# A change to a kernel

A Trainium2 kernel in raw Bass. Each change is traced through the code before it is run; then its result is given, and at the end why.

## The inputs

From the reference program:

~~~python
kernel_name = 'mk_flamingo_gated_d1_seqx_r8_3669c9'
~~~

The reference program's inputs, by name, type and shape:

~~~text
x: float32 [32, 128, 128]
ctx_1024: float32 [32, 120, 128]
mask_SxS2_ik0: int32 [128, 120]
g_xattn: float32 [1]
g_ffn: float32 [1]
L0_xattn_Wq: float32 [128, 128]
L0_xattn_bq: float32 [128]
L0_xattn_Wk: float32 [128, 128]
L0_xattn_bk: float32 [128]
L0_xattn_Wv: float32 [128, 128]
L0_xattn_bv: float32 [128]
L0_xattn_Wo: float32 [128, 128]
L0_xattn_bo: float32 [128]
L0_ffn_gate_w: float32 [128, 8]
L0_ffn_gate_b: float32 [8]
L0_ffn_w1: float32 [8, 128, 512]
L0_ffn_b1: float32 [8, 512]
L0_ffn_w2: float32 [8, 512, 128]
L0_ffn_b2: float32 [8, 128]
~~~

## The kernel

This version passes the check below. Parts that the changes do not touch are left out, as marked.

~~~python
from contextlib import ExitStack
import concourse.bass as bass
from concourse import mybir
F32 = mybir.dt.float32
F32R = mybir.dt.float32r
I32 = mybir.dt.int32
U32 = mybir.dt.uint32
ALU = mybir.AluOpType
ACT = mybir.ActivationFunctionType
AX_X = mybir.AxisListType.X
B, LQ, D = 32, 128, 128
LK = 120
# ... lines 13 to 16 left out
NG = B // GB
HG = 4
NHG = NH // HG
NP = GB * NHG
TOK = GB * LQ
KEYS = GB * LK
# ... lines 23 to 27 left out
FIRST = ("C", "K", "Z", "Q", "V")
# ... lines 29 to 33 left out
TH = TS // 128
# ... lines 35 to 40 left out
NPH = len(NTB)
# ... lines 42 to 45 left out
W_B1 = FF + NC * D
W_B2 = W_B1 + NC
WROW = W_B2 + D
NW = 6
NZ = 6
ROUTE_1, ROUTE = 4, 17
R_COUNT = 10
R_POS = 13
NTAB = 12
ZW, Z_TOK, Z_EXP = D + 4, D, D + 1
NYO = 10
NDP = NYO + 6
TRASH = 2 + NDP * TS
UB = GB // 2
# ... lines 60 to 65 stand in the diff
OPENING = ((-2, (0, 1)), (-1, (2,)))
CA = NC // TH
PAIRS = 4
DRAIN_PAIRS = {32: 4, 33: 3, 34: 2, 35: 3, 36: 2, 37: 2}
NEVER = 10 ** 6
def tile_order():
    pairs = NTB[NB - 1]
    run = -(-pairs // ((SINGLES + 1) // 2))
# ... lines 74 to 89 left out
def round_plan():
    subs, k, j = {}, B, 0
# ... lines 92 to 97 left out
OPEN = B - 1
# ... lines 99 to 106 left out
FIRST_SUB = min(PLAN, default=B)
LAST_U = min(NHG * (FIRST_SUB - 1) + 1, NHG * B - 1)
# ... lines 109 to 123 left out
def send_plan():
    plan, sent = {}, 0
    for i in range(NH2 + TH):
        most = (i % 4 == 1) if i in BESIDE else 1 if i <= max(BESIDE) else 1 + (i % 3 == 0)
        made = max(i - TH + 1, 0)
        n = made - sent if i == NH2 + TH - 1 else min(most, made - sent)
# ... lines 130 to 140 left out
def entries_of(k):
    G, p = divmod(k, GB)
    found = []
    for one in EXTRAS[p]:
        F = G + one[1] if one else -1
        if one and (0 < F if one[0] in FIRST else 0 <= F) and F < NG:
            found.append((one[0], F))
        else:
            found.append(None)
    if p == 1 and not found[0] and 0 <= G - 2 < NG:
        found[0] = ("RANK", G - 2)
    return found
def riding(F):
    return ("RANK", F) not in ENTRY
def entry_order():
    order = [(name, 0) for name in FIRST]
    for k in range(NR):
        order += [key for key in entries_of(k) if key]
# ... lines 159 to 161 left out
    G, p = divmod(k + 1, GB)
# ... lines 163 to 165 left out
def wait(eng, sem, value):
    if value > 0:
        eng.wait_ge(sem, value)
def build(nc, x, ctx, mask, g_x, g_f, wq, bq, wk, bk, wv, bv, wo, bo, gate_w, gate_b, w1, b1, w2, b2,
          ident, sel, iota, hmask, out):
    with ExitStack() as es:
        def sb(name, shape, dt=F32):
            return es.enter_context(nc.sbuf_tensor(name, shape, dt))
        def ps(name):
            return es.enter_context(nc.psum_tensor(name, [128, 512], F32))
        def sem(name):
            return es.enter_context(nc.semaphore(name))
        zs = nc.dram_tensor("zs", [ROWS, ZW], F32, kind="Internal").ap()
        res = nc.dram_tensor("res", [TRASH + 2 * B * LQ, D], F32, kind="Internal").ap()
        wpk = nc.dram_tensor("wpk", [NE, 128, WROW], F32, kind="Internal").ap()
        b2d = nc.dram_tensor("b2d", [NE, D], F32, kind="Internal").ap()
# ... lines 182 to 188 stand in the diff
        tok_i = sb("tok_i", [128, B], I32)
        tokf = sb("tokf", [128, B])
        tri_i = sb("tri_i", [128, 128], I32)
        tri = sb("tri", [128, 128], F32R)
        zero = sb("zero", [128, ZROW])
        one_f = sb("one_f", [128, 128])
        jt = sb("jt", [128, NJ])
        odd8 = sb("odd8", [128, NE])
        ones = sb("ones", [128, 128], F32R)
        ebase = sb("ebase", [128, NE])
# ... lines 199 to 205 stand in the diff
        gf = sb("gf", [128, 1])
        tx = sb("tx", [128, 1])
        tf = sb("tf", [128, 1])
        wq_sb = sb("wq_sb", [128, NHG, 32])
        wk_sb = sb("wk_sb", [128, NHG, 32])
        bq_raw = sb("bq_raw", [128, NHG])
        bk_raw = sb("bk_raw", [128, NHG])
        bqn = sb("bqn", [128, 1])
        bkn = sb("bkn", [128, 1])
        wv_sb = sb("wv_sb", [128, D])
        bv_sb = sb("bv_sb", [128, 1])
        bvb = sb("bvb", [128, 128])
        wo_sb = sb("wo_sb", [128, D])
        bo_sb = sb("bo_sb", [128, D])
# ... lines 220 to 222 left out
        b2t = sb("b2t", [NE, D])
# ... lines 224 to 230 left out
        rstd2 = sb("rstd2", [128, 2, GB])
        z1 = sb("z1", [128, GB, D])
        z2 = sb("z2", [128, 2, GB, ZW])
        z1T = sb("z1T", [128, TOK])
        cT = sb("cT", [128, KEYS])
        Q = sb("Q", [128, 2, TOK])
        Kb = sb("Kb", [128, 2, HG, KEYS])
# ... lines 238 to 245 stand in the diff
        xb = sb("xb", [128, GB, D])
        z2T = sb("z2T", [128, TOK])
        gs = sb("gs", [128, GB, NE])
        tot = sb("tot", [128, NE])
        top = sb("top", [128, GB, 8])
        idx = sb("idx", [128, GB, 8], U32)
        idxf = sb("idxf", [128, GB, 2])
# ... lines 253 to 259 left out
        CU = sb("CU", [128, B + 1, NE], F32R)
# ... lines 261 to 271 left out
        first = sb("first", [128, NPH])
# ... lines 273 to 280 left out
        tab = sb("tab", [128, NPH, 2, NTM], I32)
        wbuf = sb("wbuf", [128, NW, WROW])
        zin = sb("zin", [128, NZ, TH, ZW])
        zT = sb("zT", [128, 2, TS])
        H = sb("H", [128, 2, NC, TS])
        yo = sb("yo", [128, NYO, TH, D])
        dpos = sb("dpos", [128, NDP, TH], U32)
# ... lines 288 to 294 stand in the diff
        Eb = ps("E")
        Ob = ps("O")
        Ub = ps("U")
        in_begin = sem("in_begin")
        in_id = sem("in_id")
        in_first = sem("in_first")
        in_mask = sem("in_mask")
        in_wv = sem("in_wv")
        in_const = sem("in_const")
# ... lines 304 to 308 left out
        zs_clear = sem("zs_clear")
        out_done = sem("out_done")
        prep_dve = sem("prep_dve")
        prep_pool = sem("prep_pool")
        tanh_done = sem("tanh_done")
        const_done = sem("const_done")
        bvo_ready = sem("bvo_ready")
# ... lines 316 to 322 stand in the diff
        max_done = sem("max_done")
        t_ready = sem("t_ready")
        pt_act = sem("pt_act")
        pt_dve = sem("pt_dve")
        pv_done = sem("pv_done")
        kb_done = sem("kb_done")
        kb_first = sem("kb_first")
# ... lines 330 to 353 left out
        yg_in = [sem(f"yg_in{r}") for r in range(NYG)]
# ... lines 355 to 359 left out
        N_CONST = 16 * 9
        N_WPK = 16 * (NE + 3)
        X_PARTS = ((GB, 2 * GB), (2 * GB, B))
        C_PARTS = ((0, GB), (GB, 2 * GB), (2 * GB, B))
# ... lines 364 to 367 left out
        def bank(*key):
            return Sb[ENTRY[key]] if ENTRY[key] < NHG else Eb
        def ranked(eng, F):
            if riding(F):
                eng.wait_ge(rank_read, sum(1 for f in range(F + 1) if riding(f)))
            else:
                freed(eng, "RANK", F)
        def ready(eng, *key):
            eng.wait_ge(e_ready, ENTRY[key] + 1)
        def freed(eng, *key):
            eng.wait_ge(e_free, ENTRY[key] + 1)
# ... lines 379 to 383 left out
        def t_bank(n):
            return Ub if in_u(n) else Tb
        def u_bank(a):
            return Tb if late_u(a) else Ub
        def y_bank(m):
            return Sb[m % 2]
        def sent(r, n):
            return 16 * sum(halves(m) for m in range(r, n, NYO))
        def stored(eng):
            for r in range(NYO):
                wait(eng, y_out[r], sent(r, NT))
# ... lines 395 to 400 left out
        def unit_x(u):
            return X[:, u * UB:(u + 1) * UB, :]
        @block.sync
        def _(sp):
            sp.dma_start(X[:, 0:GB, :], x[0:GB].rearrange("b q d -> q b d")).then_inc(in_begin, 16)
            sp.dma_start(I[:], ident).then_inc(in_id, 16)
# ... lines 407 to 413 left out
            for dst, src in ((gx, g_x), (gf, g_f), (bo_sb, bo), (bg_sb, gate_b), (iota_sb, iota)):
                sp.dma_start(dst[:], src.partition_broadcast(128)).then_inc(in_const, 16)
            for dst, src in ((wo_sb[:], wo), (bv_sb[:], bv), (wg_sb[:], gate_w), (b2_sb[:], b2)):
                sp.dma_start(dst, src).then_inc(in_const, 16)
# ... lines 418 to 422 left out
            sp.dma_start(zs.rearrange("(p n r) d -> p n (r d)", p=128, r=ZROW // ZW),
                         zero[:].unsqueeze(1).broadcast_to((128, ROWS // 128 * ZW // ZROW, ZROW))).then_inc(zs_clear, 16)
# ... lines 425 to 435 left out
            def load_w(n):
                ph, i = TILES[n]
                wait(sp, yo_done, HALF0[max(n - NW + 1, 0)])
# ... lines 439 to 453 left out
            def load_results(u):
                if u >= NYG:
                    sp.wait_ge(comb_done, u - NYG + 1)
                sp.dma_start(yg[:, u % NYG, :, :, :].rearrange("p i k d -> p (i k) d"),
                             res[TRASH:].rearrange("(p c) d -> p c d", p=LQ)[:, 2 * UB * u:2 * UB * (u + 1), :]
                             ).then_inc(yg_in[u % NYG], 16)
            def result(u):
                sp.wait_ge(comb_done, u + 1)
                sp.dma_start(out[u * UB:(u + 1) * UB].rearrange("b q d -> q b d"), unit_x(u)).then_inc(out_done, 16)
# ... lines 463 to 474 left out
            for u in range(NU):
                load_results(u)
                if u >= NYG - 1:
                    result(u - NYG + 1)
            for u in range(NU - NYG + 1, NU):
# ... lines 480 to 482 left out
        def _(pe):
            mm = nc.tensor.matmul
            def entry(*key):
                if ENTRY[key] >= len(FIRST):
                    pe.wait_ge(e_free, ENTRY[key])
                return bank(*key)
            def z_entry(G):
                a = entry("Z", G)
                pe.wait_ge(z1_done, G + 1)
                for i in range(GB):
                    last = nc.tensor.transpose(a[:, i * LQ:(i + 1) * LQ], z1[:, i, :], I[:])
                last.then_inc(e_ready, 1)
            def c_entry(G):
                a = entry("C", G)
                pe.wait_ge(in_ctx[min(G, 2)], 16)
                for i in range(GB):
                    last = nc.tensor.transpose(a[:, i * LK:(i + 1) * LK], ctx_sb[:, G * GB + i, :], I[0:LK, 0:LK])
                last.then_inc(e_ready, 1)
            def k_entry(G):
                a = entry("K", G)
                freed(pe, "C", G)
                mm(a[:, 0:KEYS], wk_sb[:].rearrange("p g r -> p (g r)"), cT[:], start=True, stop=True).then_inc(e_ready, 1)
            def q_entry(G):
                a = entry("Q", G)
                freed(pe, "Z", G)
                mm(a[:], wq_sb[:].rearrange("p g r -> p (g r)"), z1T[:], start=True, stop=True).then_inc(e_ready, 1)
            def v_entry(G):
                a = entry("V", G)
                freed(pe, "C", G)
# ... lines 512 to 540 stand in the diff
                copied(pe, NHG * k + 1)
                copied(pe, NHG * k + NHG - 1)
                if i == 0:
                    freed(pe, "V", G)
                pe.wait_ge(o_free, k + 1)
                for g in range(NHG):
                    for j in range(HG):
                        mm(Ob[32 * j:32 * j + 32, 0:LQ], Vm[:, G % 2, i * HG + j, 32 * g:32 * g + 32],
                           PT[:, (NHG * k + g) % NPT, j * LQ:(j + 1) * LQ],
                           start=(g == 0), stop=(g == NHG - 1), tile_position=(0, 32 * j))
            def sums(k):
                for g in range(NHG):
                    for j in range(HG):
                        last = mm(Ob[32 * j:32 * j + 32, LQ:2 * LQ], oneV[:, g, :],
                                  PT[:, (NHG * k + g) % NPT, j * LQ:(j + 1) * LQ],
                                  start=(g == 0), stop=(g == NHG - 1), tile_position=(0, 32 * j))
                F = rank_with(k)
                if F is not None:
                    last = ranks(F, Ob[:, 2 * LQ:512])
                last.then_inc(pv_done, 1)
            def proj_entry(G):
                a = entry("PROJ", G)
                pe.wait_ge(o_free, at(G, GB, GB) + 1)
                for i in range(GB):
                    last = mm(a[:, i * D:(i + 1) * D], OT[:, G % 2, i * LQ:(i + 1) * LQ], wo_sb[:], start=True, stop=True)
                last.then_inc(e_ready, 1)
            def z2_entry(F):
                a = entry("Z2", F)
                pe.wait_ge(z2_done, F + 1)
                for i in range(GB):
                    last = nc.tensor.transpose(a[:, i * LQ:(i + 1) * LQ], z2[:, F % 2, i, 0:D], I[:])
                last.then_inc(e_ready, 1)
            def gate_entry(F):
                a = entry("GATE", F)
                freed(pe, "Z2", F)
                for i in range(GB):
                    last = mm(a[:, i * NE:(i + 1) * NE], z2T[:, i * LQ:(i + 1) * LQ], wg_sb[:], start=True, stop=True)
                last.then_inc(e_ready, 1)
            def ranks(F, a):
                c0 = F * GB
                pe.wait_ge(route_step, at(F, ROUTE, R_COUNT))
                mm(a[:, 0:GB * NE], tri[:], Mh[:].rearrange("p i e -> p (i e)"), start=True, stop=False)
                last = mm(a[:, 0:GB * NE], ones[:], CU[:, c0:c0 + GB, :].rearrange("p i e -> p (i e)"), start=False,
                          stop=True)
                if F + 1 in LAST:
                    last = mm(a[:, GB * NE:(GB + 1) * NE], ones[:], CU[:, c0 + GB, :], start=True, stop=True)
                return last
# ... lines 588 to 590 left out
            entries = {"Z": z_entry, "C": c_entry, "K": k_entry, "Q": q_entry, "V": v_entry, "PROJ": proj_entry,
                       "Z2": z2_entry, "GATE": gate_entry, "RANK": rank_entry}
            def first_product(a):
# ... lines 594 to 598 left out
                elif late_u(a):
                    copied(pe, NHG * B - 1)
# ... lines 601 to 604 left out
                for c, h in enumerate(chunks(a)):
                    last = mm(u_bank(a)[:, c * w:(c + 1) * w], wbuf[:, n % NW, h * 128:(h + 1) * 128],
                              rows, start=True, stop=True)
                last.then_inc(u_ready, 1)
            def y_step(i):
                m = STEP[i]
                y = y_bank(m)
                if m >= 2:
# ... lines 613 to 619 stand in the diff
                    pe.wait_ge(h_done, H_THROUGH[HALF0[n + 1] - 1])
                    for c in range(NC):
                        last = mm(y[:, 2 * 128:3 * 128], H[:, q // 2 % 2, c, h_part(q)],
                                  wbuf[:, n % NW, FF + c * D:FF + (c + 1) * D], start=(c == 0), stop=(c == NC - 1))
                for q in rows_in(i):
                    n, h = HALF[q]
                    c0 = 3 if i != OPENING[0][0] else 2 + q % 2
                    pe.wait_ge(z_in[n % NZ], 16 * (n // NZ + 1))
                    last = nc.tensor.transpose(y[:, c0 * 128:(c0 + 1) * 128], zin[:, n % NZ, h, 0:D], I[:])
                last.then_inc(y_ready, 1)
            def pair(keys):
                for j in keys:
                    i, q = divmod(j, 2)
                    if q == 1:
                        y_step(i)
                    elif i < NH2:
                        first_product(i)
            def round_(k):
# ... lines 638 to 662 stand in the diff
            pe.wait_ge(in_id, 16)
            c_entry(0)
# ... lines 665 to 676 stand in the diff
            pe.wait_ge(in_const, N_CONST)
            nc.tensor.transpose(Ob[0:NE, D:2 * D], b2_sb[:], I[:]).then_inc(b2p_ready, 1)
            for k in range(NR):
                round_(k)
            pair(range(PLANNED, SUBS))
        @block.scalar
# ... lines 683 to 694 stand in the diff
                nc.scalar.copy(PT[:, n % NPT, :], t_bank(n)[0:LK, :]).then_inc(pt_act, 1)
            def evict(name, G):
                key = (name, G)
                a = bank(*key)
                if name == "Z":
                    ready(act, *key)
                    nc.scalar.copy(z1T[:], a[:]).then_inc(e_free, 1)
                elif name == "V":
                    ready(act, *key)
                    if G == 0:
                        act.wait_ge(const_done, 3)
                    nc.scalar.copy(Vm[:, G % 2, :, :].rearrange("p b (g c) -> p (b g) c", g=NHG)[:, :, 0:DK],
                                   a[0:LK, :].rearrange("p (h d) -> p h d", d=DK)).then_inc(e_free, 1)
                elif name == "C":
                    ready(act, *key)
                    nc.scalar.copy(cT[:], a[:, 0:KEYS]).then_inc(e_free, 1)
                elif name == "K":
                    ready(act, *key)
                    wait(act, kb_done, G)
                    nc.scalar.activation(Kt[:], a[:, 0:KEYS], ACT.Identity, bias=bkn[:, 0:1]).then_inc(e_free, 1)
                elif name == "Z2":
                    ready(act, *key)
                    nc.scalar.copy(z2T[:], a[:]).then_inc(e_free, 1)
                elif name == "Q":
                    ready(act, *key)
                    nc.scalar.activation(Q[:, G % 2, :], a[:], ACT.Identity, bias=bqn[:, 0:1]).then_inc(e_free, 1)
            def hidden(a):
# ... lines 722 to 727 left out
                for c, h in enumerate(chunks(a)):
                    half = H[:, a // 2 % 2, h, :] if halves(n) == TH else H[:, a // 2 % 2, h, h_part(a)]
                    nc.scalar.activation(half, u_bank(a)[:, c * w:(c + 1) * w], ACT.Relu,
                                         bias=wbuf[:, n % NW, W_B1 + h:W_B1 + h + 1]).then_inc(h_done, 1)
            def pair(keys):
                for j in keys:
                    if j % 2 == 0 and j // 2 < NH2:
                        hidden(j // 2)
            def round_(k):
# ... lines 737 to 749 stand in the diff
                    nc.scalar.activation(tx[:], gx[:], ACT.Tanh).then_inc(tanh_done, 1)
                    nc.scalar.activation(tf[:], gf[:], ACT.Tanh).then_inc(tanh_done, 1)
                    act.wait_ge(b2p_ready, 1)
                    nc.scalar.copy(b2t[:], Ob[0:NE, D:2 * D]).then_inc(b2t_done, 1)
                if k < B:
                    exps(NHG * k + 2)
# ... lines 756 to 773 stand in the diff
            for k in range(NR):
                round_(k)
            pair(range(PLANNED, SUBS))
            for u in range(NU):
                act.wait_ge(yg_in[u % NYG], 16 * (u // NYG + 1))
                for i in range(u * UB, (u + 1) * UB):
                    G, r = divmod(i, GB)
                    second = yg[:, u % NYG, i % UB, 1, :]
                    ins = nc.scalar.activation(second, second, ACT.Copy, scale=pw[:, G, 1, r:r + 1])
                ins.then_inc(weighed, 1)
        @block.gpsimd
        def _(pool):
            def rstd(mv, r, done, G):
                nc.gpsimd.tensor_tensor(r[:, 0, :], mv[:, :, 1], eps4[:], ALU.add).then_inc(done, 1)
                pool.wait_ge(done, at(G, 2, 1))
                nc.gpsimd.tensor_tensor(r[:, 1, :], r[:, 0, :], mhalf4[:], ALU.pow).then_inc(done, 1)
            def normalise(dst, G, mv, r, done, r_done, batches=range(GB)):
                pool.wait_ge(r_done, at(G, 2, 2))
                for i in batches:
                    ins = nc.gpsimd.tensor_scalar(dst[:, i, :], batch_x(G, i), mv[:, i, 0:1], r[:, 1, i:i + 1],
                                                  ALU.subtract, ALU.mult)
                if batches[-1] == GB - 1:
                    ins.then_inc(done, 1)
            def masked_keys(G, heads):
                if heads[0] == 0:
                    freed(pool, "K", G)
                    if G >= 2:
                        pool.wait_ge(s_ready, NP * (G - 1))
                for j in heads:
                    ins = nc.gpsimd.tensor_scalar(Kb[:, G % 2, j, :], Kt[:], hm[:, j:j + 1], None, ALU.mult)
                if heads[-1] == HG - 1:
                    ins.then_inc(kb_done, 1)
            def residual_base(G):
                if G >= 1:
                    freed(pool, "PROJ", G - 1)
                nc.gpsimd.tensor_tensor(xb[:], group_x(G), bo_sb[:].unsqueeze(1).broadcast_to((128, GB, D)),
                                        ALU.add).then_inc(xb_done, 1)
            def behind_sums(k):
                if 1 <= k <= B:
# ... lines 813 to 854 left out
            def rows(F):
                if 0 <= F < NG:
# ... lines 857 to 860 left out
                    normalise(z2[:, F % 2, :, 0:D], F, mv2[:], rstd2[:], z2_done, rstd2_done)
            def round_(k):
                G, p = divmod(k, GB)
                if p == 0 and k < B:
# ... lines 865 to 873 left out
                elif p == 1 and k < B:
# ... lines 875 to 880 left out
                elif p == 2 and k < B:
                    rows(G - 1)
                    keys(G + 1, 2)
                elif p == 3 and k < B:
# ... lines 885 to 892 left out
                else:
                    if k == B:
# ... lines 895 to 901 left out
            nc.gpsimd.iota(tok_i[:], pattern=[[2, B]], base=TRASH, channel_multiplier=2 * B)
# ... lines 903 to 905 left out
            nc.gpsimd.memset(z2[:, :, :, D:ZW], 0.0)
# ... lines 907 to 910 left out
            pool.wait_ge(ln1_step, at(0, 2, 2))
            rstd(mv1[:, 0], rstd1[:, 0], rstd1_done, 0)
            nc.gpsimd.memset(Vm[:, 0, :, :], 0.0).then_inc(const_done, 1)
            freed(pool, "K", 0)
            nc.gpsimd.tensor_scalar(Kb[:, 0, 0, :], Kt[:], hm[:, 0:1], None, ALU.mult).then_inc(kb_done, 1)
            nc.gpsimd.memset(Vm[:, 1, :, :], 0.0).then_inc(const_done, 1)
            pool.wait_ge(ln1_step, at(1, 2, 2))
# ... lines 918 to 924 stand in the diff
            for i in range(NH2 + TH):
                drain(i)
        @block.vector
        def _(dve):
            v = nc.vector
            def apart():
                v.memset(spare[0:1, :], 0.0)
            def stats(stat, mv, G, step):
                wait(dve, step, at(G, 2, 0))
                for i in range(GB):
                    ins = v.bn_stats(stat[:, i, :], batch_x(G, i))
                ins.then_inc(step, 1)
                dve.wait_ge(step, at(G, 2, 1))
                apart()
# ... lines 939 to 950 stand in the diff
                v.tensor_copy(PT[:, n % NPT, :], t_bank(n)[0:LK, :]).then_inc(pt_dve, 1)
            def slots(F, a):
                ins = v.tensor_tensor(pe8[:], a[:, 0:GB * NE].rearrange("p (i e) -> p i e", i=GB),
                                      ebase[:].unsqueeze(1).broadcast_to((128, GB, NE)), ALU.add)
                if F + 1 in LAST:
                    ins = v.tensor_scalar(tot[:], a[:, GB * NE:(GB + 1) * NE],
                                          float(-HS if F + 1 == NG else 1 - TS), None, ALU.add)
                return ins
            def unload(k):
                dve.wait_ge(pv_done, k + 1)
                G, i = divmod(k, GB)
                v.reciprocal(orec[:], Ob[:, LQ:2 * LQ]).then_inc(orec_done, 1)
                F = rank_with(k)
                if F is not None:
                    slots(F, Ob[:, 2 * LQ:512]).then_inc(rank_read, 1)
                dve.wait_ge(orec_done, k + 1)
                if i == 0 and G >= 2:
                    ready(dve, "PROJ", G - 2)
                v.tensor_tensor(OT[:, G % 2, i * LQ:(i + 1) * LQ], Ob[:, 0:LQ], orec[:], ALU.mult).then_inc(o_free, 1)
            def residual(G):
                ready(dve, "PROJ", G)
                dve.wait_ge(xb_done, G + 1)
                v.tensor_tensor(group_x(G), bank("PROJ", G)[:].rearrange("p (i d) -> p i d", i=GB), xb[:],
                                ALU.add).then_inc(e_free, 1)
            def route(F, part):
                count = [(0, 0, ROUTE_1, R_COUNT, R_COUNT, R_POS)[part]]
                def then(ins, needed=True):
                    count[0] += 1
                    ins.then_inc(route_step, 1)
                    if needed:
                        dve.wait_ge(route_step, at(F, ROUTE, count[0]))
                if part == 0:
                    ready(dve, "GATE", F)
                    v.tensor_tensor(gs[:], bank("GATE", F)[:, 0:GB * NE].rearrange("p (i e) -> p i e", i=GB),
                                    bg_sb[:].unsqueeze(1).broadcast_to((128, GB, NE)),
                                    ALU.add).then_inc(e_free, 1)
                elif part == 1:
                    freed(dve, "GATE", F)
                    apart()
                    for i in range(GB):
                        ins = v.max(top[:, i, :], gs[:, i, :])
                    then(ins)
                    apart()
                    for i in range(GB):
                        ins = v.max_index(idx[:, i, :], top[:, i, :], gs[:, i, :])
                    then(ins)
# ... lines 997 to 999 left out
                elif part == 2:
                    dve.wait_ge(route_step, at(F, ROUTE, ROUTE_1))
                    c0 = F * GB
                    for k in range(2):
                        ins = v.tensor_tensor(hot[:, F, k, :, :], iota_sb[:].unsqueeze(1).broadcast_to((128, GB, NE)),
                                              idxf[:, :, k].unsqueeze(2).broadcast_to((128, GB, NE)), ALU.is_equal)
                    then(ins)
                    then(v.tensor_tensor(Mh[:], hot[:, F, 0, :, :], hot[:, F, 1, :, :], ALU.add))
                    for i in range(GB):
                        then(v.tensor_tensor(CU[:, c0 + i + 1, :], CU[:, c0 + i, :].bitcast(F32),
                                             Mh[:, i, :].bitcast(F32), ALU.add))
# ... lines 1011 to 1014 left out
                elif part == 4:
                    ranked(dve, F)
                    then(v.tensor_tensor(pm[:], hot[:, F, :, :, :], pe8[:].unsqueeze(1).broadcast_to((128, 2, GB, NE)), ALU.mult))
                    then(v.tensor_reduce(posf[:, F, :, :], pm[:], AX_X, ALU.add))
# ... lines 1019 to 1023 left out
                else:
                    dve.wait_ge(ediff_done, F + 1)
                    then(v.tensor_scalar(esum[:], ediff[:], 1.0, None, ALU.add))
                    then(v.reciprocal(prec[:], esum[:]))
                    then(v.tensor_scalar(pw[:, F, 0, :], prec[:], tf[:, 0:1], None, ALU.mult))
                    then(v.tensor_tensor(pw[:, F, 1, :], pw[:, F, 0, :], ediff[:], ALU.mult), False)
                    assert count[0] == ROUTE
            def table(b, part):
                nt = NTB[b]
                count = [(0, 1, 5, 9, NTAB)[part]]
                def then(ins, needed=True):
                    count[0] += 1
                    ins.then_inc(table_step, 1)
                    if needed:
                        dve.wait_ge(table_step, NTAB * b + count[0])
                if part == 0:
                    if b < NB:
                        ranked(dve, LAST[b] - 1)
                        v.tensor_tensor(tcmp[:], jt[:].unsqueeze(1).broadcast_to((128, NE, NJ)),
                                        tot[:].unsqueeze(2).broadcast_to((128, NE, NJ)),
                                        ALU.is_lt).then_inc(tot_read, 1)
                        dve.wait_ge(tot_read, b + 1)
                        then(v.tensor_reduce(all8[:], tcmp[:], AX_X, ALU.add))
                    else:
                        v.scalar_tensor_tensor(odd8[:], all8[:], float(TS), tot[:], ALU.mult, ALU.subtract).then_inc(tot_read, 1)
# ... lines 1049 to 1051 left out
                        then(v.scalar_tensor_tensor(all8[:], all8[:], 2.0, odd8[:], ALU.mult, ALU.add))
                elif part == 1:
                    then(v.tensor_tensor(nt8[:], all8[:], used[:, 0:NE], ALU.subtract), False)
                    then(v.tensor_tensor(g8[:], all8[:], used[:, 1:NE + 1], ALU.subtract))
                    then(v.tensor_tensor(tend[:], upto[:], nt8[:].unsqueeze(1).broadcast_to((128, NE, NE)), ALU.mult))
                    then(v.tensor_reduce(end8[:], tend[:], AX_X, ALU.add))
                    assert count[0] == 5
                elif part == 2:
                    then(v.tensor_tensor(icmp[:, 0:nt, :], end8[:].unsqueeze(1).broadcast_to((128, nt, NE)),
                                         it[:, 0:nt].unsqueeze(2).broadcast_to((128, nt, NE)), ALU.is_le))
                    then(v.tensor_tensor(imul[:, 0:nt, :], icmp[:, 0:nt, :], g8[:].unsqueeze(1).broadcast_to((128, nt, NE)),
                                         ALU.mult), False)
                    then(v.tensor_reduce(exf[:, b, 0:nt], icmp[:, 0:nt, :], AX_X, ALU.add))
                    then(v.tensor_reduce(stf[:, 0:nt], imul[:, 0:nt, :], AX_X, ALU.add))
                    assert count[0] == 9
                elif part == 3:
                    then(v.scalar_tensor_tensor(rowa[:, 0:nt], exf[:, b, 0:nt], float(CAP // UNIT[b]), it[:, 0:nt], ALU.mult, ALU.add))
                    v.tensor_scalar(tab[:, b, 1, 0:nt], exf[:, b, 0:nt], float(NE - 1), None, ALU.min)
                    then(v.scalar_tensor_tensor(rowt[:, 0:nt], rowa[:, 0:nt], first[:, b:b + 1], stf[:, 0:nt], ALU.add,
                                                ALU.subtract))
                    then(v.tensor_scalar(tab[:, b, 0, 0:nt], rowt[:, 0:nt], float(UNIT[b]), float(ROWS - UNIT[b]), ALU.mult,
                                         ALU.min), False)
                    assert count[0] == NTAB
                else:
                    def kept(ins, n):
                        ins.then_inc(used_step, 1)
                        dve.wait_ge(used_step, 5 * b + n)
                    kept(v.tensor_tensor(st8[:], end8[:], nt8[:], ALU.subtract), 1)
                    kept(v.tensor_scalar(left8[:], st8[:], -1.0, float(nt), ALU.mult, ALU.add), 2)
                    kept(v.scalar_tensor_tensor(left8[:], left8[:], 0.0, nt8[:], ALU.max, ALU.min), 3)
                    kept(v.tensor_tensor(used[:, 0:NE], used[:, 0:NE], left8[:], ALU.add), 4)
                    if b < NB - 1:
                        kept(v.tensor_scalar(first[:, b + 1:b + 2], used[:, 0:1], 1.0, None, ALU.add), 5)
                    else:
                        kept(v.tensor_scalar(used[:, 0:NE], used[:, 0:NE], float(TH), None, ALU.mult), 5)
                        kept(v.tensor_scalar(first[:, NB:NB + 1], used[:, 0:1], float(TH), None, ALU.add), 6)
            def y_step(i):
# ... lines 1089 to 1092 left out
                if rows:
                    n, h = HALF[rows[-1]]
                    hs = halves(n)
                    if rows[0] == HALF0[n]:
                        b, c = TILES[n]
                        v.scalar_tensor_tensor(dsum[:, n % NDP, 0:hs], zin[:, n % NZ, 0:hs, Z_EXP], exf[:, b, c:c + 1],
                                               zin[:, n % NZ, 0:hs, Z_TOK], ALU.not_equal, ALU.add).then_inc(dsum_done, 1)
# ... lines 1100 to 1104 left out
                    if len(rows) == 2:
                        ins = v.tensor_copy(zT[:, rows[0] // 2 % 2, :], y[:, 2 * 128:4 * 128])
                    else:
                        ins = v.tensor_copy(zt_part(rows[0]), y[:, 3 * 128:4 * 128])
                    ins.then_inc(zt_done, 1)
                q = rows_out(i)
                if q is not None:
                    n, h = HALF[q]
                    wait(dve, y_out[n % NYO], sent(n % NYO, n))
                    v.tensor_tensor(yo[:, n % NYO, h, :], y[:, 2 * 128:3 * 128], wbuf[:, n % NW, W_B2:WROW],
                                    ALU.add).then_inc(yo_done, 1)
# ... lines 1116 to 1121 left out
            def combine(u):
                for i in range(u * UB, (u + 1) * UB):
                    G, r = divmod(i, GB)
                    dve.wait_ge(yg_in[u % NYG], 16 * (u // NYG + 1))
                    v.scalar_tensor_tensor(batch_x(G, r), yg[:, u % NYG, i % UB, 0, :], pw[:, G, 0, r:r + 1], batch_x(G, r),
                                           ALU.mult, ALU.add).then_inc(comb_first, 1)
                dve.wait_ge(comb_first, UB * (u + 1))
                dve.wait_ge(weighed, u + 1)
                v.tensor_tensor(unit_x(u), unit_x(u), yg[:, u % NYG, :, 1, :], ALU.add).then_inc(comb_done, 1)
            done = [0]
            def made(ins, needed=True):
                done[0] += 1
                ins.then_inc(prep_dve, 1)
                if needed:
                    dve.wait_ge(prep_dve, done[0])
            def round_(k):
# ... lines 1138 to 1152 stand in the diff
                    unload(k - 1)
# ... lines 1154 to 1159 stand in the diff
                    dve.wait_ge(in_x[0], 16)
                    stats(stat1, mv1[:, 1], 1, ln1_step)
                step(ks[1:2])
                if k == B + 2:
                    dve.wait_ge(rstd2_done, 2 * NG)
                    dve.wait_ge(scat[(NG - 1) % 2], 16 * 2 * GB * ((NG - 1) // 2))
                    for i in range(GB):
                        ins = v.tensor_scalar(z2[:, (NG - 1) % 2, i, 0:D], batch_x(NG - 1, i), mv2[:, i, 0:1],
                                              rstd2[:, 1, i:i + 1], ALU.subtract, ALU.mult)
                    ins.then_inc(z2_done, 1)
                step(ks[3:4])
                if second and second[0] in taken:
                    taken[second[0]](second[1])
# ... lines 1173 to 1178 left out
                step(ks[5:6])
                step(ks[7:8])
                if p == 1 and 0 <= G - 1 < NG:
                    freed(dve, "PROJ", G - 1)
# ... lines 1183 to 1200 left out
                    route(G - 1, 1)
                if k == OPEN:
                    for i, _ in OPENING:
                        y_step(i)
            taken = {"PROJ": residual,
                     "GATE": lambda F: route(F, 0), "RANK": lambda F: route(F, 3)}
            dve.wait_ge(in_begin, 16)
# ... lines 1208 to 1214 stand in the diff
                r = slice(32 * g, 32 * g + 32)
                v.tensor_scalar(bqn[r, :], bq_raw[r, g:g + 1], isq, None, ALU.mult)
                ins = v.tensor_copy(bkn[r, :], bk_raw[r, g:g + 1])
            made(ins)
            dve.wait_ge(rstd1_done, 2)
            for i in range(GB):
                ins = v.tensor_scalar(z1[:, i, :], batch_x(0, i), mv1[:, 0, i, 0:1], rstd1[:, 0, 1, i:i + 1], ALU.subtract, ALU.mult)
# ... lines 1222 to 1228 stand in the diff
            ins.then_inc(kb_first, 1)
            made(v.tensor_reduce(mtmp[:, 0:1], mbias[:], AX_X, ALU.max))
            made(v.tensor_scalar(mtmp[:, 1:2], mtmp[:, 0:1], 0.0, None, ALU.is_equal))
            made(v.reciprocal(mtmp[:, 2:3], mtmp[:, 1:2]))
            made(v.tensor_tensor(mtmp[:, 3:4], mtmp[:, 1:2], mtmp[:, 2:3], ALU.mult), False)
            dve.wait_ge(prep_pool, 4)
            v.memset(one_f[:], 1.0)
            v.tensor_copy(tokf[:], tok_i[:])
            v.tensor_copy(own[:].rearrange("p n h -> p (n h)"), own_i[:])
            made(v.tensor_copy(it[:], it_i[:]))
            made(v.tensor_copy(ones[:], one_f[:]), False)
            made(v.tensor_scalar(tri[:], tri_i[:], 0.0, None, ALU.is_gt), False)
            v.memset(first[:], 1.0)
            v.memset(used[:], 0.0)
            v.tensor_scalar(ebase[:], it[:, 0:NE], float(CAP), float(TS), ALU.mult, ALU.add)
# ... lines 1244 to 1249 stand in the diff
            step(range(PLANNED, SUBS))
            for u in range(NU):
                combine(u)
def kernel(x, ctx_1024, mask_SxS2_ik0, g_xattn, g_ffn, L0_xattn_Wq, L0_xattn_bq, L0_xattn_Wk, L0_xattn_bk,
           L0_xattn_Wv, L0_xattn_bv, L0_xattn_Wo, L0_xattn_bo, L0_ffn_gate_w, L0_ffn_gate_b, L0_ffn_w1,
           L0_ffn_b1, L0_ffn_w2, L0_ffn_b2):
    import numpy as np
# ... lines 1257 to 1267 left out
    hmask = (r[:, None] // 8 % 4 == np.arange(HG)[None, :]).astype(np.float32)
    c = np.ascontiguousarray
    a = np.asarray
    arrays = {
# ... lines 1272 to 1274 left out
        "wv": c(a(L0_xattn_Wv).T), "bv": c(a(L0_xattn_bv).reshape(D, 1)),
# ... lines 1276 to 1287 left out
    out = nc.dram_tensor("out_0", (B, LQ, D), F32, kind="ExternalOutput").ap()
# ... lines 1289 to 1291 left out
~~~

## The check

Each version is built for the chip and then run in the instruction-level simulator with its race detector on. The run must end, and the outputs must be finite and agree with the reference within bounds. A version can fail by a data race, a semaphore race, a deadlock, NaN or inf, wrong values, a read of memory that it has not written, or a refusal by the build. The simulator fills memory that was never written with NaN and refuses most reads of bytes that still belong to an earlier tile.

## Change 1, to the kernel above

~~~diff
--- before.py
+++ after.py
@@ -60,6 +60,7 @@
 NU = B // UB
 NYG = 6
 NPT = 8
+NPB = 8
 ZROW = 8 * ZW
 NIT = 48
 LEAD = TH + 1
@@ -182,7 +183,6 @@
         X = sb("X", [128, B, D])
         ctx_sb = sb("ctx_sb", [LK, B, D])
         I = sb("I", [128, 128])
-        I_r = sb("I_r", [128, 128], F32R)
         iota_sb = sb("iota_sb", [128, NE])
         it_i = sb("it_i", [128, NIT], I32)
         it = sb("it", [128, NIT])
@@ -199,7 +199,6 @@
         upto = sb("upto", [128, NE, NE])
         hm = sb("hm", [128, HG])
         mbias = sb("mbias", [128, LK])
-        mb_r = sb("mb_r", [128, LK], F32R)
         mask_i = sb("mask_i", [128, LK], I32)
         mtmp = sb("mtmp", [128, 4])
         gx = sb("gx", [128, 1])
@@ -238,8 +237,8 @@
         Kt = sb("Kt", [128, KEYS])
         Vm = sb("Vm", [LK, 2, GB * HG, NHG * (32 + DK)])
         oneV = sb("oneV", [LK, NHG, 32])
-        nmax = sb("nmax", [128, 4, HG])
-        P = sb("P", [128, 4, HG, LK])
+        nmax = sb("nmax", [128, NPB, HG])
+        P = sb("P", [128, NPB, HG, LK])
         PT = sb("PT", [LK, NPT, HG * LQ])
         orec = sb("orec", [128, LQ])
         OT = sb("OT", [128, 2, TOK])
@@ -288,7 +287,7 @@
         dsum = sb("dsum", [128, NDP, TH])
         own_i = sb("own_i", [128, NDP * TH], I32)
         own = sb("own", [128, NDP, TH])
-        yg = sb("yg", [128, NYG, UB, 2, D])
+        yg = P[:].rearrange("p n j k -> p (n j k)")[:, 0:NYG * UB * 2 * D].rearrange("p (n i k d) -> p n i k d", n=NYG, i=UB, k=2)
         spare = sb("spare", [128, 1])
         Sb = [ps(f"S{g}") for g in range(NHG)]
         Tb = ps("T")
@@ -316,7 +315,7 @@
         e_ready = sem("e_ready")
         e_free = sem("e_free")
         s_ready = sem("s_ready")
-        s_free = sem("s_free")
+        p_done = sem("p_done")
         ln1_step = sem("ln1_step")
         rstd1_done = sem("rstd1_done")
         z1_done = sem("z1_done")
@@ -512,29 +511,23 @@
                 for i in range(GB):
                     last = mm(a[0:LK, i * D:(i + 1) * D], cT[:, i * LK:(i + 1) * LK], wv_sb[:], start=True, stop=True)
                 last.then_inc(e_ready, 1)
-            def add_mask(n):
-                if n < NHG:
-                    freed(pe, FIRST[n], 0)
-                else:
-                    pe.wait_ge(s_free, n - NHG + 1)
-                mm(Sb[n % NHG][:, 0:HG * LK].rearrange("p (j k) -> p j k", j=HG), I_r[:],
-                   mb_r[:].unsqueeze(1).broadcast_to((128, HG, LK)), start=True, stop=False)
             def scores(k):
                 G, i = divmod(k, GB)
                 if i == 0:
                     freed(pe, "Q", G)
                     pe.wait_ge(kb_done, G + 1)
                     pe.wait_ge(kb_first, 1)
+                wait(pe, max_done, NHG * k)
                 for g in range(NHG):
                     r = slice(32 * g, 32 * g + 32)
                     mm(Sb[g][:, 0:HG * LK].rearrange("p (j k) -> p j k", j=HG), Q[r, G % 2, i * LQ:(i + 1) * LQ],
-                       Kb[r, G % 2, :, i * LK:(i + 1) * LK], start=False, stop=True,
+                       Kb[r, G % 2, :, i * LK:(i + 1) * LK], start=True, stop=True,
                        tile_position=(32 * g, 0)).then_inc(s_ready, 1)
             def transposes(n):
-                pe.wait_ge(s_free, n + 1)
+                pe.wait_ge(p_done, n + 1)
                 copied(pe, prior_t(n))
                 for j in range(HG):
-                    last = nc.tensor.transpose(t_bank(n)[0:LK, j * LQ:(j + 1) * LQ], P[:, n % 4, j, :], I[:])
+                    last = nc.tensor.transpose(t_bank(n)[0:LK, j * LQ:(j + 1) * LQ], P[:, n % NPB, j, :], I[:])
                 last.then_inc(t_ready, 1)
             def values(k):
                 G, i = divmod(k, GB)
@@ -613,7 +606,7 @@
                     wait(pe, yo_done, YO_THROUGH[m - 2])
                     wait(pe, zt_done, ZT_THROUGH[m - 2])
                 else:
-                    pe.wait_ge(s_free, NHG * (B - 1) + m + 1)
+                    pe.wait_ge(max_done, NHG * (B - 1) + m + 1)
                 q = rows_out(i)
                 if q is not None:
                     n = HALF[q][0]
@@ -638,25 +631,25 @@
                 ks = PLAN.get(k, [])
                 old, new = 0 <= k - 1 < B, k + 1 < B
                 first, second = entries_of(k)
-                if first:
+                if first and k >= B:
                     entries[first[0]](first[1])
                 if old:
                     values(k - 1)
                     sums(k - 1)
                 for g in range(NHG):
                     pair(ks[2 * g:2 * g + 2])
-                    if new:
-                        add_mask(NHG * (k + 1) + g)
                     if k < B:
                         transposes(NHG * k + g)
-                    if g == 1 and second:
+                    if g == 1 and new:
+                        scores(k + 1)
+                    if g == 2 and first and k < B:
+                        entries[first[0]](first[1])
+                    if g == (3 if k < B else 1) and second:
                         entries[second[0]](second[1])
                 if k == 0:
-                    pe.wait_ge(prep_dve, 16)
+                    pe.wait_ge(prep_dve, 14)
                     pe.wait_ge(b2t_done, 1)
                     mm(Ob[:, 0:D], bvb[:], wo_sb[:], start=True, stop=True).then_inc(bvo_ready, 1)
-                if new:
-                    scores(k + 1)
                 if k == OPEN:
                     for i, _ in OPENING:
                         y_step(i)
@@ -665,12 +658,8 @@
             pe.wait_ge(in_first, N_FIRST)
             k_entry(0)
             z_entry(0)
-            pe.wait_ge(prep_dve, 5)
-            add_mask(0)
-            add_mask(1)
+            pe.wait_ge(prep_dve, 1)
             q_entry(0)
-            add_mask(2)
-            add_mask(3)
             scores(0)
             pe.wait_ge(in_wv, 16)
             v_entry(0)
@@ -683,12 +672,10 @@
         def _(act):
             def exps(n):
                 act.wait_ge(max_done, n + 1)
-                wait(act, t_ready, n - 3)
-                a = Sb[n % NHG]
                 for j in range(HG):
-                    ins = nc.scalar.activation(P[:, n % 4, j, :], a[:, j * LK:(j + 1) * LK], ACT.Exp,
-                                               bias=nmax[:, n % 4, j:j + 1])
-                ins.then_inc(s_free, 1)
+                    a = P[:, n % NPB, j, :]
+                    ins = nc.scalar.activation(a, a, ACT.Exp, bias=nmax[:, n % NPB, j:j + 1], scale=-1.0)
+                ins.then_inc(p_done, 1)
             def copy_pt(n):
                 act.wait_ge(t_ready, n + 1)
                 wait(act, pv_done, n // NHG - 1)
@@ -737,13 +724,18 @@
                 ks = PLAN.get(k, [])
                 G, p = divmod(k, GB)
                 first, second = entries_of(k)
+                before = entries_of(k - 1)[1] if k else None
                 if k < B:
                     exps(NHG * k)
-                pair(ks[0:1])
+                if before and k <= B:
+                    evict(*before)
+                if first and k >= B:
+                    pair(ks[0:1])
+                    evict(*first)
+                else:
+                    pair(ks[0:1])
                 if k < B:
                     exps(NHG * k + 1)
-                if first:
-                    evict(*first)
                 if k == 0:
                     evict("V", 0)
                     act.wait_ge(in_const, N_CONST)
@@ -756,18 +748,20 @@
                 pair(ks[2:3])
                 if k < B:
                     exps(NHG * k + 3)
-                if second:
+                if second and k >= B:
                     evict(*second)
                 pair(ks[4:5])
                 if k < B:
                     copy_pt(NHG * k + 2)
+                    if first:
+                        evict(*first)
                     copy_pt(NHG * k + 3)
                 pair(ks[6:7])
                 if p == 0 and 0 <= G - 2 < NG:
                     act.wait_ge(route_step, at(G - 2, ROUTE, ROUTE_1))
                     nc.scalar.activation(ediff[:], diff[:], ACT.Exp).then_inc(ediff_done, 1)
             evict("C", 0)
-            act.wait_ge(prep_dve, 3)
+            act.wait_ge(prep_dve, 2)
             evict("K", 0)
             evict("Z", 0)
             evict("Q", 0)
@@ -918,7 +912,7 @@
             rstd(mv1[:, 1], rstd1[:, 1], rstd1_done, 1)
             ready(pool, "Z", 0)
             normalise(z1, 1, mv1[:, 1], rstd1[:, 1], z1_done, rstd1_done)
-            pool.wait_ge(prep_dve, 16)
+            pool.wait_ge(prep_dve, 14)
             pool.wait_ge(o_free, 1)
             for k in range(B + 1):
                 round_(k)
@@ -939,12 +933,13 @@
                 for i in range(GB):
                     ins = v.bn_aggr(mv[:, i, :], stat[:, i, :])
                 ins.then_inc(step, 1)
-            def row_max(n):
+            def masked(n):
                 dve.wait_ge(s_ready, n + 1)
-                if n >= 4:
-                    dve.wait_ge(s_free, n - 3)
-                v.tensor_reduce(nmax[:, n % 4, :], Sb[n % NHG][:, 0:HG * LK].rearrange("p (j k) -> p j k", j=HG),
-                                AX_X, ALU.max, negate=True).then_inc(max_done, 1)
+                wait(dve, t_ready, n - NPB + 1)
+                for j in range(HG):
+                    ins = v.tensor_tensor_reduce(P[:, n % NPB, j, :], Sb[n % NHG][:, j * LK:(j + 1) * LK], mbias[:], -1.0, 3e38,
+                                                 ALU.add, ALU.min, nmax[:, n % NPB, j:j + 1])
+                ins.then_inc(max_done, 1)
             def copy_pt(n):
                 dve.wait_ge(t_ready, n + 1)
                 wait(dve, pv_done, n // NHG - 1)
@@ -1138,15 +1133,6 @@
                 ks = PLAN.get(k, [])
                 G, p = divmod(k, GB)
                 first, second = entries_of(k)
-                if k < B:
-                    for g in range(NHG):
-                        row_max(NHG * k + g)
-                if k == 0:
-                    dve.wait_ge(in_const, N_CONST)
-                    dve.wait_ge(tanh_done, 2)
-                    made(v.tensor_scalar(wo_sb[:], wo_sb[:], tx[:, 0:1], None, ALU.mult), False)
-                    made(v.tensor_scalar(bo_sb[:], bo_sb[:], tx[:, 0:1], None, ALU.mult), False)
-                    made(v.tensor_scalar(bvb[:], one_f[:], bv_sb[:, 0:1], None, ALU.mult), False)
                 if first and first[0] in taken:
                     taken[first[0]](first[1])
                 if 0 <= k - 1 < B:
@@ -1154,6 +1140,15 @@
                 if k < B:
                     copy_pt(NHG * k)
                     copy_pt(NHG * k + 1)
+                if k == 0:
+                    dve.wait_ge(in_const, N_CONST)
+                    dve.wait_ge(tanh_done, 2)
+                    made(v.tensor_scalar(wo_sb[:], wo_sb[:], tx[:, 0:1], None, ALU.mult), False)
+                    made(v.tensor_scalar(bo_sb[:], bo_sb[:], tx[:, 0:1], None, ALU.mult), False)
+                    made(v.tensor_scalar(bvb[:], one_f[:], bv_sb[:, 0:1], None, ALU.mult), False)
+                if k + 1 < B:
+                    for g in range(NHG):
+                        masked(NHG * (k + 1) + g)
                 if k == 0:
                     dve.wait_ge(bvo_ready, 1)
                     v.scalar_tensor_tensor(bo_sb[:], Ob[:, 0:D], mtmp[:, 3:4], bo_sb[:], ALU.mult, ALU.add).then_inc(o_free, 1)
@@ -1208,7 +1203,6 @@
             isq = 1.0 / float(DK) ** 0.5
             stats(stat1, mv1[:, 0], 0, ln1_step)
             dve.wait_ge(in_id, 16)
-            made(v.tensor_copy(I_r[:], I[:]), False)
             dve.wait_ge(in_first, N_FIRST)
             made(v.tensor_scalar(wq_sb[:], wq_sb[:], isq, None, ALU.mult), False)
             for g in range(NHG):
@@ -1222,7 +1216,6 @@
             ins.then_inc(z1_done, 1)
             dve.wait_ge(in_mask, 16)
             made(v.tensor_scalar(mbias[:], mask_i[:], 0.0, MASKED, ALU.is_equal, ALU.mult))
-            made(v.tensor_copy(mb_r[:], mbias[:]), False)
             freed(dve, "K", 0)
             for j in range(1, HG):
                 ins = v.tensor_scalar(Kb[:, 0, j, :], Kt[:], hm[:, j:j + 1], None, ALU.mult)
@@ -1244,6 +1237,8 @@
             v.tensor_scalar(jt[:], it[:, 0:NJ], float(TS), None, ALU.mult)
             made(v.tensor_tensor(upto[:], it[:, 0:NE].unsqueeze(1).broadcast_to((128, NE, NE)),
                                  it[:, 0:NE].unsqueeze(2).broadcast_to((128, NE, NE)), ALU.is_le))
+            for g in range(NHG):
+                masked(g)
             dve.wait_ge(const_done, 3)
             for k in range(NR):
                 round_(k)
~~~

### Trace

**Step 1. The hunks, in order.**
- Constants: `NPB = 8`.
- Buffers: `I_r` and `mb_r` go. `nmax` and `P` go from 4 to 8 slots. `yg` becomes a view of `P`.
- Semaphores: `s_free` goes, `p_done` arrives.
- PE `add_mask` goes. `scores` waits on `max_done` and writes Sb with `start=True`. `transposes` waits on `p_done` and reads `P[:, n % NPB]`.
- PE `y_step` for m < 2 waits on `max_done`.
- PE `round_`: for k < B the first entry moves to g == 2 and the second to g == 3. `scores(k+1)` moves to g == 1. A `prep_dve` wait goes from 16 to 14.
- PE opening: `prep_dve` 5 becomes 1, and the mask matmuls go.
- ACT: `exps` works in place on `P`. A second entry is evicted one round later, a first entry between the last two copies. `prep_dve` 3 becomes 2.
- Pool: `prep_dve` 16 becomes 14.
- DVE: `row_max` becomes `masked` (`tensor_tensor_reduce`), run for k+1 after the two copies. The `made` block moves, two casts go, and `masked(0..3)` runs before the loop.

**Step 2. Shapes and space.** `TOK` fills a 512-column bank and LQ = 128, so GB = 4, NG = 8, UB = 2. The `yg` view needs 6·2·2·128 = 3072 elements, and `P` has 8·4·120 = 3840. `P` grows by 7680 bytes, while the old `yg` gave back 12288. No space question remains.

**Step 3. Arithmetic of `masked`.** If the operands are scale -1.0, start 3e38, add, min, then P = -(S + mask), and `nmax` is the minimum, which is minus the row maximum. `scale=-1.0` in `exps` then gives exp(S + mask - max). One input is in PSUM and one in SBUF; the Trainium skill's VectorE/PSUM rule allows at most one tensor input from PSUM. The Trainium skill does not give this builder's argument order. `mbias` is written by a `made` that waits before any later read.

**Step 4. `prep_dve` counts.** New order: wq 1, bias 2, mbias 3, mtmp 4 to 7, it 8, ones 9, tri 10, upto 11, wo 12, bo 13, bvb 14. PE needs wq (1), ACT needs the biases (2), PE needs bvb (14), and Pool waits for 14 as well. All three constants agree.

**Step 5. Slot reuse of `P` and `nmax`.** `masked(n)` waits for `t_ready >= n-7`, which is `transposes(n-8)` complete. That transposition waited for `p_done`, so `exps(n-8)` has read `nmax`. For n = 8 the wait is 1 and is met by `transposes(0)`. Closed by `wait(dve, t_ready, n - NPB + 1)`.

**Step 6. Score banks.** Does `scores(0)` overwrite C, K, Z or Q in S0 to S3? It waits `freed(pe, "Q", 0)`, e_free >= 4, and ACT evicts C, K, Z, Q in that order. For k = 1, `max_done >= 4` says all four banks were read. `y_step` with m = 0, 1 waits for `max_done` 125 and 126, the last score reads of S0 and S1. Ordered.

**Step 7. `yg` over `P`.** Can a result load land before the last transposition reads `P`? `transposes(127)` is in PE round 31. The final tiles' matmuls come later on PE, and matmuls complete in order. Their `y_ready`, `yo_done` and store completions precede the loads if the left-out lines call `stored(sp)`. Those lines are unseen; the data dependence of the results points the same way.

**Step 8. A first entry taken by DVE.** DVE round k begins with `if first and first[0] in taken: taken[first[0]](first[1])`. Only afterwards does it run `unload(k-1)`, `copy_pt(4k)` and `copy_pt(4k+1)`. PE now issues that entry at g == 2, behind `transposes(4k)`, `(4k+1)` and `(4k+2)`. Each has `copied(pe, prior_t(n))`, and only two banks serve them: `return Ub if in_u(n) else Tb`. Three transpositions into at most two banks need at least one copy from this round, `copy_pt(4k)` or `copy_pt(4k+1)`, both on DVE. So a PROJ, GATE or RANK as first entry in any round k < 32 would form a cycle. Does one occur?

**Step 9. Which entries come first.** `EXTRAS` is left out, so the printed lines have to bound it. Each p has two places, eight in all, and each group needs C, K, Z, Q, V, PROJ, Z2 and GATE, which is eight. The first place at p = 1 is therefore in use.
- If it holds C, K, Z, Q or V with F = G+1, then at G = 7 F is 8, which fails `F < NG`, so `found[0]` is None. Then `if p == 1 and not found[0] and 0 <= G - 2 < NG` makes it `("RANK", 5)` at k = 29, still below B.
- If it holds V with F = G, `values(4G)` in that same PE round waits `freed(pe, "V", G)` before the entry is issued at g == 2. PE then waits for itself from k = 5.
- If it holds PROJ or GATE, step 8 applies directly.
- Z2 there would need group G-2, too late for the RANK of G-2 in that round.

The guard `0 < F if one[0] in FIRST` suggests V with offset 0. Its likely place is p = 0, because in the passing round 0 ACT evicted `first` before V 0. That leaves the first bullet as the likely table.

**Step 10. Round 29 by hand.** `first = ("RANK", 5)`. DVE enters `route(5, 3)`. Its body is not printed. It is the consumer named in `taken`, and ACT's `evict` has no RANK branch, so it must wait for that entry's `e_ready` and free it. PE does `values(28)` and `sums(28)`, with `o_free >= 29` already met by round 28 and the extra bo increment. It passes `transposes(116)`, then by `transposes(117)` or `(118)` waits for a copy of 116 or 117. Those copies stand on DVE behind `route(5, 3)`. The RANK matmuls stand on PE behind the transpositions. Before the change the entry was at the head of the PE round, so the cycle was absent.

**Step 11. Other entries.** Z2 first and GATE second at p = 3: ACT runs `copy_pt(4k+2)`, evicts Z2, and PE then issues GATE at g == 3. DVE takes a second entry after both its copies and `masked`, so no cycle forms. An ACT second entry is evicted in round k+1 behind `exps(4k+4)`, whose `max_done` comes from DVE round k. At k = 32 `before` still covers the second entry of round 31. The order of `e_free` increments is kept.

**Step 12. Weighing.** Arithmetic, counts, slots and the alias hold as far as printed. The moved first entry puts the RANK matmuls behind transpositions that need copies DVE makes only after consuming that RANK. This does not depend on timing. The doubt lies in the unseen `EXTRAS` and part 3 of `route`. The forecast is that the engines wait on each other for ever, most likely in round 29.

Verdict before the run: it deadlocks (chance of passing: 17 in 100).

### Result

The version deadlocked.

~~~text
DeadlockException: Deadlock detected!
simulate(): machine quiescent with 18 timeline(s) still parked — deadlock:
  Core 0: DVE waits for PE, PE waits for DVE.
  Core 0: DVE is stuck at I-8453 (TensorTensor, kernel.py:948): e_ready (Sem121) is 58 and must be >= 59. PE I-3604 (Matmult, kernel.py:579) would add 1, but comes 7 instructions after I-3596, where PE is stuck; 8 more instructions would add to it.
  Core 0: PE is stuck at
~~~

## Trying a fix

Steps 8 and 10 found it: DVE's TensorTensor awaits `e_ready` 59, stopped at 58, while PE's Matmult adding it lies 7 instructions past its stop, whose reason is cut off. A repair must issue DVE-taken first entries before the transpositions; PE's order alone needs changing.

~~~diff
--- before.py
+++ after.py
@@ -632,5 +632,6 @@
                 old, new = 0 <= k - 1 < B, k + 1 < B
                 first, second = entries_of(k)
-                if first and k >= B:
+                ahead = first and (k >= B or first[0] in ("PROJ", "GATE", "RANK"))
+                if ahead:
                     entries[first[0]](first[1])
                 if old:
@@ -643,5 +644,5 @@
                     if g == 1 and new:
                         scores(k + 1)
-                    if g == 2 and first and k < B:
+                    if g == 2 and first and not ahead:
                         entries[first[0]](first[1])
                     if g == (3 if k < B else 1) and second:
~~~

The RANK matmuls now precede the round's transpositions, so DVE can pass its entry and reach both copies. The entry's `e_free` wait needs only the previous round's last entry, which ACT evicts with nothing from DVE's round k. Entry order and counts stay the same. The risk is a fault the stop hid: the last rounds, or `yg` over `P`, whose load waits are partly unprinted. A pass is likely. Chance of passing: 82 in 100.

The patched version passed the check.

The run confirms that the patch cures the cycle in the simulator; it was not run on a chip. "A repair must issue DVE-taken first entries before the transpositions" is too strong: DVE could instead take them behind its two copies. The patch gives up the later PE place for RANK, and for any first PROJ or GATE, whose presence below B rests on left-out `EXTRAS`. So does the forecast's "which ACT evicts".

## Why change 1 failed

The deciding rule is in-order issue on each engine plus a wait that nothing can meet; it comes from the code and the message. The message cuts off what PE waits for: that it is a transposition's wait for a DVE copy is read from the code, and the passing patch fits it. Before the change, PE issued the first entry at the head of its round, ahead of every transposition of that round that needs a DVE copy, so DVE could take it first. The Trainium skill's hang page names unsatisfiable waits as a cause, so a chip would hang too (not run).

The trace in hindsight. Steps 8 to 10 decided it, and they hold. The recounts hold as well: 14 for `prep_dve`, `o_free` 29 after `unload(27)` plus the extra increment, 125 and 126 for `max_done`, and 12288 against 7680 bytes.

Steps 8 and 9 rested on left-out `in_u`, `prior_t` and `EXTRAS`. Placing V at p = 0 was a likelihood, not a proof. Since ACT evicted `first` before V 0 in the passing round 0, that place is likely empty at k = 0. V with offset 0 gives that, but PROJ, Z2 or GATE of an earlier group would give it too.

Round 29 also stays likely: if 40 FIRST entries and six each of PROJ, Z2 and GATE precede RANK of group 5, that makes 58, and it is the 59th. Step 10 inferred the body of `route(5, 3)`; the message shows that the read goes through `slots`. Step 7 left the `yg` alias resting on unseen load waits. The patched version keeps that alias and passes, which settles it for the simulator only.

To carry over. When a producer's work is moved later within one engine's round, check that the consumer engine's read of it moved behind whatever the newly preceding instructions need from that engine, directly or through another engine. Include rare rounds where a fallback such as `("RANK", G - 2)` fills the place.
